# A change to a kernel

A Trainium2 kernel in Tile for eight cores. Each change is traced through the code before it is run; then its result is given, and at the end why.

## The inputs

From the reference program:

~~~python
kernel_name = 'mk_flamingo_gated_d1_seqx_r8_c4bdaf'
~~~

The reference program's inputs, by name, type and shape, before any split over the cores:

~~~text
x: bfloat16 [64, 64, 128]
ctx_1024: bfloat16 [64, 64, 128]
g_xattn: bfloat16 [1]
g_ffn: bfloat16 [1]
L0_ffn_shared_w1: bfloat16 [512, 128]
L0_ffn_shared_w2: bfloat16 [128, 512]
L0_ffn_experts_w1: bfloat16 [8, 512, 128]
L0_ffn_experts_w2: bfloat16 [8, 128, 512]
L0_ffn_gate_w: bfloat16 [8, 128]
~~~

## The kernel

This version passes the check below.

~~~python
import concourse.bass as bass
import concourse.tile as tile
from concourse import mybir
from concourse.replica_groups import get_dma_mask_from_physical, logical_to_physical_core_id
from concourse.libnrt import PhysicalAddress
F32 = mybir.dt.float32
BF16 = mybir.dt.bfloat16
ALU = mybir.AluOpType
ACT = mybir.ActivationFunctionType
ENG = mybir.EngineType
P = 128
TOK = 512
GROUPS = ((0, 1), (P, 2), (3 * P, 1))
NG = len(GROUPS)
NE = 8
NX = NE + 1
QUAD = 4
HID = 512
NJ = HID // P
LAG = 3
EPS = 1e-5
BATCH = 64
def input_shard_spec():
    return {
        "x": (("core_a", "core_b", "hbm"), None, None),
        "ctx_1024": (("core_a", "core_b", "hbm"), None, None),
        "L0_ffn_experts_w1": (("core_b", "hbm"), None, None),
        "L0_ffn_experts_w2": (("core_b", "hbm"), None, None),
    }
def place(k, ab):
    return 1 + ab if k == 0 else 3 + (QUAD - 1) * ab + k - 1
COLUMN = {place(k, ab): 2 * k + ab for k in range(QUAD) for ab in range(2)}
def kernel(tc, ins, outs):
    nc = tc.nc
    with (
        tc.sbuf_pool(name="const", bufs=1) as const,
        tc.sbuf_pool(name="work", bufs=1) as work,
        tc.sbuf_pool(name="hp", bufs=4) as hp,
        tc.psum_pool(name="pup", bufs=4) as pup,
        tc.psum_pool(name="pdn", bufs=2) as pdn,
        tc.psum_pool(name="ptr", bufs=2) as ptr,
    ):
        wT = [const.tile([P, 2, NJ, P], BF16, name=f"wT{e}") for e in range(NX)]
        recv = [work.tile([P, 8, nb, P], BF16, name=f"recv{g}") for g, (_, nb) in enumerate(GROUPS)]
        res = [work.tile([P, nb, P], BF16, name=f"res{g}") for g, (_, nb) in enumerate(GROUPS)]
        with tc.collective(replica_groups=[list(range(8))],
                           shared_outs=[r[:] for r in recv] + [w[:] for w in wT[3:]],
                           sems=2 * NG + 2 * QUAD) as cc:
            with tc.manual_schedule(engines={ENG.PE, ENG.Activation, ENG.DVE, ENG.Pool, ENG.SP}):
                body(tc, nc, cc, ins, outs[0], const, work, hp, pup, pdn, ptr, wT, recv, res)
def body(tc, nc, cc, ins, out, const, work, hp, pup, pdn, ptr, wT, recv, res):
    def tokens(name, g):
        lo, nb = GROUPS[g]
        return ins[name].rearrange("b s d -> (b s) d")[lo:lo + nb * P].rearrange("(p b) d -> p b d", b=nb)
    xt = [work.tile([P, nb, P], BF16, name=f"xt{g}") for g, (_, nb) in enumerate(GROUPS)]
    kt = [work.tile([P, nb, P], BF16, name=f"kt{g}") for g, (_, nb) in enumerate(GROUPS)]
    w1 = [const.tile([P, NJ, P], BF16, name=f"w1_{e}") for e in range(3)]
    w2 = [const.tile([P, HID], BF16, name=f"w2_{e}") for e in range(3)]
    gx = const.tile([P, 1], BF16, name="gx")
    gf = const.tile([P, 1], BF16, name="gf")
    gwt = const.tile([NE, P], BF16, name="gwt")
    ew1 = ins["L0_ffn_experts_w1"].rearrange("e (p j) d -> e p j d", j=NJ)
    ew2 = ins["L0_ffn_experts_w2"]
    nc.sync.dma_start(out=xt[0][:], in_=tokens("x", 0))
    nc.scalar.dma_start(out=kt[0][:], in_=tokens("ctx_1024", 0))
    nc.scalar.dma_start(out=kt[1][:], in_=tokens("ctx_1024", 1))
    nc.scalar.dma_start(out=xt[1][:], in_=tokens("x", 1))
    nc.sync.dma_start(out=w1[1][:], in_=ew1[0])
    nc.sync.dma_start(out=w1[0][:], in_=ins["L0_ffn_shared_w1"].rearrange("(p j) d -> p j d", j=NJ))
    nc.sync.dma_start(out=w2[1][:], in_=ew2[0])
    nc.sync.dma_start(out=w2[0][:], in_=ins["L0_ffn_shared_w2"][:, :])
    nc.sync.dma_start(out=gwt[:], in_=ins["L0_ffn_gate_w"][:, :])
    nc.sync.dma_start(out=w1[2][:], in_=ew1[1])
    nc.sync.dma_start(out=w2[2][:], in_=ew2[1])
    nc.sync.dma_start(out=gf[:], in_=ins["g_ffn"][:].partition_broadcast(P))
    nc.sync.dma_start(out=xt[2][:], in_=tokens("x", 2))
    nc.sync.dma_start(out=kt[2][:], in_=tokens("ctx_1024", 2))
    ident = const.tile([P, P], BF16, name="ident")
    perm = const.tile([NE, NE], BF16, name="perm")
    perms = const.tile([NE, 2 * NE], BF16, name="perms")
    mhalf = const.tile([P, 2], F32, name="mhalf")
    tg = const.tile([P, 4], F32, name="tg")
    masks = {nb: const.tile([P, nb, nb, P], F32, name=f"mask{nb}") for nb in (1, 2)}
    zero = const.tile([P, P], BF16, name="zero")
    nc.vector.memset(ident[:], 0.0)
    nc.vector.memset(zero[:], 0.0)
    nc.gpsimd.affine_select(out=ident[:], in_=ident[:], compare_op=ALU.not_equal, fill=1.0,
                            base=0, pattern=[[-1, P]], channel_multiplier=1)
    nc.vector.memset(mhalf[:], -0.5)
    for nb in (1, 2):
        m, n = masks[nb], BATCH // nb
        nc.vector.memset(m[:], 0.0)
        for k in range(P // n):
            nc.vector.memset(m[k * n:k * n + n, :, :, k * n:k * n + n], 1.0)
    def triangle(nb):
        m = masks[nb]
        for b, c in ((0, slice(0, nb)), (1, slice(1, 2)), (1, slice(0, 1))):
            n = c.stop - c.start
            if b < nb:
                nc.gpsimd.affine_select(out=m[:, b, c], in_=m[:, b, c],
                                        compare_op=ALU.is_gt if (b, c.start) == (1, 0) else ALU.is_ge, fill=0.0,
                                        base=0, pattern=([[0, n]] if n > 1 else []) + [[1, P]],
                                        channel_multiplier=-1)
    triangle(1)
    nc.gpsimd.dma_start(out=gx[:], in_=ins["g_xattn"][:].partition_broadcast(P))
    nc.scalar.preload_act_table(ACT.Silu)
    st = {}
    both = lambda f: [f(g, nb) for g, (_, nb) in enumerate(GROUPS)]
    kT = both(lambda g, nb: work.tile([P, nb, P], BF16, name=f"kT{g}"))
    q = both(lambda g, nb: work.tile([P, nb, P], BF16, name=f"q{g}"))
    pT = both(lambda g, nb: work.tile([P, nb, nb, P], BF16, name=f"pT{g}"))
    x1 = both(lambda g, nb: work.tile([P, nb, P], F32, name=f"x1_{g}"))
    xn = both(lambda g, nb: work.tile([P, nb, P], BF16, name=f"xn{g}"))
    xT = both(lambda g, nb: work.tile([P, nb, P], BF16, name=f"xT{g}"))
    acc = both(lambda g, nb: work.tile([P, nb, P], F32, name=f"acc{g}"))
    gates = both(lambda g, nb: work.tile([P, nb, NE], F32, name=f"gates{g}"))
    tiles = lambda g: range(GROUPS[g][1])
    sps, aps, gtmp = {}, {}, {}
    def copy(eng, dst, src):
        (eng.copy if eng is nc.scalar else eng.tensor_copy)(dst, src)
    def stats(src, g, tag):
        nb = GROUPS[g][1]
        s6 = work.tile([P, nb, 6], F32, name=f"s6{tag}{g}")
        mv = work.tile([P, nb, 2], F32, name=f"mv{tag}{g}")
        rs = work.tile([P, nb], F32, name=f"rs{tag}{g}")
        for b in tiles(g):
            nc.vector.bn_stats(s6[:, b], src[:, b])
        for b in tiles(g):
            nc.vector.bn_aggr(mv[:, b], s6[:, b])
        nc.vector.tensor_scalar(rs[:], mv[:, :, 1], EPS, None, ALU.add)
        nc.gpsimd.tensor_tensor(rs[:], rs[:], mhalf[:, 0:nb], ALU.pow)
        st[tag, g] = mv, rs
    def norm(dst, src, g, tag, eng):
        mv, rs = st[tag, g]
        for b in tiles(g):
            eng.tensor_scalar(dst[:, b], src[:, b], mv[:, b, 0:1], rs[:, b:b + 1], ALU.subtract, ALU.mult)
    def warm(n):
        wps = pdn.tile([P, P], F32, name="dps")
        for _ in range(n):
            nc.tensor.matmul(wps[:], lhsT=zero[:], rhs=zero[:], start=True, stop=True)
    def prep(e, which, eng):
        tps = ptr.tile([P, NJ, P], BF16, name="tps")
        src = w1[e] if which == 0 else w2[e].rearrange("d (p j) -> d j p", j=NJ)
        for j in range(NJ):
            nc.tensor.transpose(tps[:, j], src[:, j], ident[:])
        copy(eng, wT[e][:, which], tps[:])
    def keys(g, eng):
        kps = ptr.tile([P, GROUPS[g][1], P], BF16, name="tps")
        for b in tiles(g):
            nc.tensor.transpose(kps[:, b], kt[g][:, b], ident[:])
        copy(eng, kT[g][:], kps[:])
    def scores(g):
        nb = GROUPS[g][1]
        sps[g] = pup.tile([P, nb, nb, P], F32, name="ups")
        for b in tiles(g):
            nc.tensor.matmul(sps[g][:, b], lhsT=kT[g][:, b], rhs=kT[g][:], start=True, stop=True)
    def masked(g):
        nc.vector.tensor_tensor(pT[g][:], sps[g][:], masks[GROUPS[g][1]][:], ALU.mult)
    def attend(g):
        aps[g] = ptr.tile([P, GROUPS[g][1], P], F32, name="tps")
        for c in tiles(g):
            nc.tensor.matmul(aps[g][:, c], lhsT=ident[:], rhs=q[g][:, c], start=True, stop=False)
            for b in tiles(g):
                nc.tensor.matmul(aps[g][:, c], lhsT=pT[g][:, b, c], rhs=q[g][:, b],
                                 start=False, stop=(b == GROUPS[g][1] - 1))
    def residual(g):
        nc.vector.scalar_tensor_tensor(x1[g][:], aps[g][:], tg[:, 0:1], xt[g][:], ALU.mult, ALU.add)
    def transposed(g, eng):
        xps = ptr.tile([P, GROUPS[g][1], P], BF16, name="tps")
        for b in tiles(g):
            nc.tensor.transpose(xps[:, b], xn[g][:, b], ident[:])
        copy(eng, xT[g][:], xps[:])
    def gate_rows():
        gps = ptr.tile([P, NE], F32, name="tps")
        nc.tensor.matmul(gps[:], lhsT=gwt[:], rhs=perm[:], start=True, stop=True)
        gwT = const.tile([P, NE], BF16, name="gwT")
        nc.scalar.copy(gwT[:], gps[:])
        return gwT
    def top2(g):
        nb = GROUPS[g][1]
        lps = ptr.tile([P, nb, NE], F32, name="tps")
        for b in tiles(g):
            nc.tensor.matmul(lps[:, b], lhsT=xT[g][:, b], rhs=rows[0][:], start=True, stop=True)
        lg = work.tile([P, nb, NE], F32, name=f"lg{g}")
        m8 = work.tile([P, nb, 8], F32, name=f"m8{g}")
        df = work.tile([P, nb, 1], F32, name=f"df{g}")
        th = work.tile([P, nb, 1], F32, name=f"th{g}")
        nc.vector.tensor_copy(lg[:], lps[:])
        for b in tiles(g):
            nc.vector.max(m8[:, b], lg[:, b])
        nc.vector.tensor_tensor(df[:], m8[:, :, 0:1], m8[:, :, 1:2], ALU.subtract)
        nc.scalar.activation(th[:], df[:], ACT.Tanh, scale=0.5)
        gtmp[g] = lg, m8, th
    def softmax2(g):
        lg, m8, th = gtmp[g]
        nb = GROUPS[g][1]
        ga = work.tile([P, nb, 1], F32, name=f"ga{g}")
        gb = work.tile([P, nb, 1], F32, name=f"gb{g}")
        t1 = work.tile([P, nb, NE], F32, name=f"t1{g}")
        t2 = work.tile([P, nb, NE], F32, name=f"t2{g}")
        v = nc.vector
        v.tensor_scalar(ga[:], th[:], tg[:, 1:2], None, ALU.mult)
        v.tensor_scalar(gb[:], th[:], tg[:, 3:4], tg[:, 2:3], ALU.mult, ALU.add)
        for b in tiles(g):
            v.tensor_scalar(t1[:, b], lg[:, b], m8[:, b, 0:1], ga[:, b], ALU.is_ge, ALU.mult)
            v.tensor_scalar(t2[:, b], lg[:, b], m8[:, b, 1:2], gb[:, b], ALU.is_ge, ALU.mult)
        v.tensor_tensor(gates[g][:], t1[:], t2[:], ALU.add)
    def share(ab):
        for arm in tc.SwitchCoreId([ENG.Pool], n=128):
            rank = arm.logical % 8
            me = rank % QUAD
            phys = lambda r: logical_to_physical_core_id(arm.logical - rank + r)
            if ab == 0:
                nc.gpsimd.tensor_copy(perm[:], perms[:, 2 * me:2 * me + NE])
            for k in range(1, QUAD):
                there = phys(rank - me + (me - k) % QUAD)
                to = PhysicalAddress.from_phys(there, node_id=arm.node_id_4)
                cc.remote_dma(wT[place(k, ab)][:], wT[place(0, ab)][:], remote_sem=cc.sems[QUAD * ab + k],
                              pid=to.pnc, routing_id=to.rid,
                              dma_engine_mask=get_dma_mask_from_physical(phys(rank), there))
            for k in range(1, QUAD):
                mask = get_dma_mask_from_physical(phys(rank - me + (me + k) % QUAD), phys(rank))
                cc.wait_inc(cc.sems[QUAD * ab + k], bin(mask).count("1"), acquire=[wT[place(k, ab)][:]])
    warm(20)
    stats(xt[0], 0, "a")
    triangle(2)
    for k in range(2):
        nc.gpsimd.tensor_copy(perms[:, k * NE:(k + 1) * NE], ident[0:NE, 0:NE])
    keys(0, nc.vector)
    warm(4)
    scores(0)
    norm(q[0], xt[0], 0, "a", nc.vector)
    prep(1, 0, nc.scalar)
    nc.scalar.activation(tg[:, 0:1], gx[:], ACT.Tanh)
    masked(0)
    attend(0)
    residual(0)
    prep(0, 0, nc.scalar)
    prep(1, 1, nc.scalar)
    prep(0, 1, nc.scalar)
    stats(x1[0], 0, "b")
    keys(1, nc.scalar)
    stats(xt[1], 1, "a")
    share(0)
    norm(xn[0], x1[0], 0, "b", nc.vector)
    prep(2, 0, nc.scalar)
    scores(1)
    transposed(0, nc.vector)
    prep(2, 1, nc.scalar)
    share(1)
    norm(q[1], xt[1], 1, "a", nc.vector)
    masked(1)
    nc.scalar.activation(tg[:, 1:2], gf[:], ACT.Tanh)
    nc.vector.tensor_scalar(tg[:, 2:3], tg[:, 1:2], 0.5, None, ALU.mult)
    nc.vector.tensor_scalar(tg[:, 3:4], tg[:, 1:2], -0.5, None, ALU.mult)
    steps = []
    for g, (_, nb) in enumerate(GROUPS):
        steps += [(g, e, s) for e in range(NX) for s in range(nb)]
    first = [steps.index((g, 0, 0)) for g in range(NG)]
    hid, dps, rows = {}, {}, []
    def up(k):
        g, e, s = steps[k]
        nb = GROUPS[g][1]
        js = NJ // nb
        ups = pup.tile([P, js, nb * P], F32, name="ups")
        for j in range(js):
            nc.tensor.matmul(ups[:, j], lhsT=wT[e][:, 0, s * js + j], rhs=xT[g][:], start=True, stop=True)
        hid[k] = hp.tile([P, js, nb, P], BF16, name="hid")
        nc.scalar.activation(hid[k][:], ups[:], ACT.Silu)
    def down(k):
        g, e, s = steps[k]
        nb = GROUPS[g][1]
        js = NJ // nb
        if s == 0:
            dps[g, e] = [pdn.tile([P, nb, P], F32, name="dps")]
        d = dps[g, e][0]
        for b in tiles(g):
            for j in range(js):
                nc.tensor.matmul(d[:, b], lhsT=hid[k][:, j, b], rhs=wT[e][:, 1, s * js + j],
                                 start=(s == 0 and j == 0 and b == 0), stop=(s == nb - 1 and j == js - 1),
                                 skip_group_check=True)
        if s == nb - 1:
            for b in tiles(g):
                gate = tg[:, 1:2] if e == 0 else gates[g][:, b, COLUMN[e]:COLUMN[e] + 1]
                nc.vector.scalar_tensor_tensor(
                    (res if e == NX - 1 else acc)[g][:, b], d[:, b], gate,
                    (x1 if e == 0 else acc)[g][:, b], ALU.mult, ALU.add)
    def gated(g):
        top2(g)
        softmax2(g)
    hooks = {
        2: [lambda: rows.append(gate_rows()), lambda: gated(0)],
        3: [lambda: attend(1), lambda: residual(1)],
        4: [lambda: stats(x1[1], 1, "b"), lambda: norm(xn[1], x1[1], 1, "b", nc.vector)],
        8: [lambda: transposed(1, nc.scalar)],
        10: [lambda: gated(1)],
        11: [lambda: keys(2, nc.scalar), lambda: stats(xt[2], 2, "a")],
        12: [lambda: scores(2)],
        13: [lambda: norm(q[2], xt[2], 2, "a", nc.vector), lambda: masked(2)],
        15: [lambda: attend(2), lambda: residual(2)],
        16: [lambda: stats(x1[2], 2, "b")],
        18: [lambda: norm(xn[2], x1[2], 2, "b", nc.vector)],
        20: [lambda: transposed(2, nc.scalar)],
        23: [lambda: gated(2)],
    }
    for k in range(len(steps) + LAG):
        for f in hooks.get(k, ()):
            f()
        if k < len(steps):
            up(k)
        if k >= LAG:
            down(k - LAG)
            for g in range(NG):
                if k - LAG + 1 == (first[g + 1] if g + 1 < NG else len(steps)):
                    gather(tc, nc, cc, out, recv, res, g)
def gather(tc, nc, cc, out, recv, res, g):
    near, far = cc.sems[2 * QUAD + 2 * g:2 * QUAD + 2 * g + 2]
    lo, nb = GROUPS[g]
    ov = out.rearrange("b s d -> (b s) d").rearrange("(r t) d -> r t d", t=TOK)[:, lo:lo + nb * P]
    ov = ov.rearrange("r (p b) d -> p r b d", b=nb)
    for arm in tc.SwitchCoreId([ENG.Pool, ENG.SP], n=128):
        rank = arm.logical % 8
        phys = [logical_to_physical_core_id(arm.logical - rank + r) for r in range(8)]
        engines = [0] + [get_dma_mask_from_physical(phys[r], phys[0]) for r in range(1, 8)]
        count = [bin(m).count("1") for m in engines]
        if rank == 0:
            cc.wait_entry_barrier(synchronizes=[recv[g][:]])
            nc.sync.dma_start(out=ov[:, 0], in_=res[g][:])
            cc.wait_inc(near, sum(count[1:4]), acquire=[recv[g][:, 1:4]])
            cc.wait_inc(far, sum(count[4:8]), acquire=[recv[g][:, 4:8]])
            nc.sync.dma_start(out=ov[:, 1:4], in_=recv[g][:, 1:4])
            nc.sync.dma_start(out=ov[:, 4:8], in_=recv[g][:, 4:8])
        else:
            root = PhysicalAddress.from_phys(phys[0], node_id=arm.node_id_4)
            cc.remote_dma(recv[g][:, rank], res[g][:], remote_sem=near if rank < 4 else far, pid=root.pnc,
                          routing_id=root.rid, dma_engine_mask=engines[rank])
~~~

## The check

Each version is built for the chip and then run in the instruction-level simulator with its race detector on. The run must end, and the outputs must be finite and agree with the reference within bounds. A version can fail by a data race, a semaphore race, a deadlock, NaN or inf, wrong values, a read of memory that it has not written, or a refusal by the build. The simulator fills memory that was never written with NaN and refuses most reads of bytes that still belong to an earlier tile. Tile gives a tile its slot at its first write; tiles of one tag take their slots in the order in which the code first writes them, while other ready work may be reordered; a deadlock over slots is found when the kernel is built.

## Change 1, to the kernel above

~~~diff
--- before.py
+++ after.py
@@ -127,8 +127,7 @@
             nc.vector.bn_stats(s6[:, b], src[:, b])
         for b in tiles(g):
             nc.vector.bn_aggr(mv[:, b], s6[:, b])
-        nc.vector.tensor_scalar(rs[:], mv[:, :, 1], EPS, None, ALU.add)
-        nc.gpsimd.tensor_tensor(rs[:], rs[:], mhalf[:, 0:nb], ALU.pow)
+        nc.gpsimd.tensor_scalar(rs[:], mv[:, :, 1], EPS, -0.5, ALU.add, ALU.pow)
         st[tag, g] = mv, rs
     def norm(dst, src, g, tag, eng):
         mv, rs = st[tag, g]
~~~

### Trace

1. The diff has one hunk, in `stats`. It removes `nc.vector.tensor_scalar(rs[:], mv[:, :, 1], EPS, None, ALU.add)` and `nc.gpsimd.tensor_tensor(rs[:], rs[:], mhalf[:, 0:nb], ALU.pow)`. It adds `nc.gpsimd.tensor_scalar(rs[:], mv[:, :, 1], EPS, -0.5, ALU.add, ALU.pow)`. The buffers are `mv` [P, nb, 2], `rs` [P, nb] and `mhalf` [P, 2], all F32. No PSUM bank, semaphore argument or pool tag changes.

2. Is the arithmetic the same? The old pair gives `rs = mv[:, :, 1] + EPS`, then `rs ** -0.5`. The new line applies op0 `ALU.add` with 1e-5 and op1 `ALU.pow` with -0.5, in that order. For a variance of 1.0 both give about 0.999995. The passing `v.tensor_scalar(gb[:], th[:], tg[:, 3:4], tg[:, 2:3], ALU.mult, ALU.add)` shows the same argument order: first scalar with first op, second with second. The exponent reaches pow as the right operand, as `mhalf` did. The base is nonnegative variance plus a positive EPS, so no NaN arises from a negative base.

3. Do shapes match? For g=0, nb=1: `mv[:, :, 1]` is [128, 1], and `rs` is [128, 1]. For g=1, nb=2: the input is [128, 2] with a step of two F32 elements, 8 bytes; the output is [128, 2] with unit step. For g=2, nb=1 again. The Trainium skill's GPSIMD page puts its slow-read cliff above an 8-byte step, and that concerns speed. Every start is a multiple of four bytes.

4. Who writes the bytes before the first read? `nc.vector.bn_aggr(mv[:, b], s6[:, b])` writes both columns of each `mv[:, b]`, for b=0 when nb=1 and b=0,1 when nb=2. The new Pool instruction reads column 1 after that. Earlier the VectorE add read `mv` behind `bn_aggr` on one engine; now the edge crosses from VectorE to Pool. Tile derives it from the access to tile `mv`, as it derived the old `rs` edge from VectorE to Pool. The new instruction is the first write of `rs`, reads none of its old bytes, and covers it whole.

5. Is the reader still ordered? `norm` runs `eng.tensor_scalar(..., mv[:, b, 0:1], rs[:, b:b + 1], ...)` with `eng` equal to `nc.vector` in each call. It needs the Pool result, the same edge as before. `mv` now has a Pool reader, but names such as `mva0`, `mvb0`, `mva1` are distinct and each is written once, so no later overwrite races with it.

6. Can the Pool order close a cycle? First trip: `stats(xt[0], 0, "a")` puts the instruction ahead of `triangle(2)`. Middle: `stats(x1[0], 0, "b")` and `stats(xt[1], 1, "a")` precede `share(0)`. Last: `stats(x1[2], 2, "b")` comes from hook 16, in group 1's steps, before the gather of group 1. The pow occupied each of these positions already. Its prerequisite was a VectorE add that itself needed `bn_aggr`; now it needs `bn_aggr` directly. No new upstream event is introduced.

7. Do the eight Pool cores matter? The predecessor and successor Pool instructions do not write `mv` or `rs`, and the operation stays within each partition. Tile derives the waits of the other Pool instructions from their own accesses, so no wait vital to another buffer goes with the removed pow.

8. Does the leftover `mhalf` cause trouble? It is still allocated and memset but has no reader. Space is unchanged, and an unread written tile leaves no uncovered read.

9. Is the instruction legal on Pool? Operands are in SBUF, F32, from partition 0, with two immediates, so the PSUM ban is not touched. `ALU.pow` on Pool is used by the removed tensor_tensor line, and the two-op form is used on VectorE. The combination of tensor_scalar, pow and Pool occurs nowhere else in the code, and the use of an `mhalf` tile for a constant exponent hints that a scalar form may have been avoided. The Trainium skill does not say which ALU operations Pool accepts in tensor_scalar. The printed lines show no refusal, but this point remains the one open risk.

10. Weighing: data flow, values and queue order all hold. The riskiest new access is Pool's read of `mv[:, :, 1]`, closed by the tracked write in `nc.vector.bn_aggr(mv[:, b], s6[:, b])`. The forecast is a pass; a build refusal of the Pool pow form would be the first failure if there is one.

Verdict before the run: it passes the check (chance of passing: 60 in 100).

### Result

The version was refused by the build.

~~~text
AssertionError: tensor_scalar on nc.gpsimd: op0=add and op1=pow must each be one of bypass, add, subtract, mult, max, min, is_equal, is_gt, is_ge, is_le, is_lt, the Pool engine's TENSOR_SCALAR op set (neuron-cc: NCC_IXCG966 "Instruction engine check failed (Pool)"; a bit-vector op pair is a Vector-engine-only form there, NCC_IBIR766). not_equal and the bit-vector ops run on nc.vector.tensor_scalar; divide, pow, mod and abs_max on neither engine's tensor_scalar
~~~

## Trying a fix

Step 9 left this form open: the build refuses op1=pow in Pool's `tensor_scalar`, while op0=add is listed. VectorE's form excludes pow too. The repair must keep both operations on Pool, with pow in the already accepted `tensor_tensor` with `mhalf`; `stats` is the only such place.

~~~diff
--- before.py
+++ after.py
@@ -128,5 +128,6 @@
         for b in tiles(g):
             nc.vector.bn_aggr(mv[:, b], s6[:, b])
-        nc.gpsimd.tensor_scalar(rs[:], mv[:, :, 1], EPS, -0.5, ALU.add, ALU.pow)
+        nc.gpsimd.tensor_scalar(rs[:], mv[:, :, 1], EPS, None, ALU.add)
+        nc.gpsimd.tensor_tensor(rs[:], rs[:], mhalf[:, 0:nb], ALU.pow)
         st[tag, g] = mv, rs
     def norm(dst, src, g, tag, eng):
~~~

Add is in the list for Pool's `tensor_scalar`, and the pow line is the one that passed before. The new edge is Pool to Pool through `rs`; Tile tracks it, and both instructions start at partition 0, so each core reads its own 16 partitions. No tile or semaphore count is added. The small remaining risk is a refusal of the strided input or of the single-op form on Pool. Chance of passing: 93 in 100.

The patched version passed the check.

The run confirms that the build accepts the add on Pool and that the outputs agree with the reference; the patched version was not run on a chip. The patch cures the fault. It gives up the single fused instruction but keeps `stats` free of the VectorE add. "The repair must keep both operations on Pool" follows from the change's aim; the message only bars pow from `tensor_scalar`. No other place needs mending.

## Why change 1 failed

The deciding rule is the build's: each op of a `tensor_scalar` is judged against the op set of that instruction on that engine, and the message sets no condition on the operands. The first call, `stats(xt[0], 0, "a")`, already emits the refused form, so shapes and group play no part. Before the change, `tensor_scalar` did only the add, and the exponent came from a tile filled with -0.5 through `tensor_tensor`, another instruction form.

On a chip. The build refuses this version, so no program exists and nothing reaches a chip.

The trace in hindsight. Step 9 reached the right place and then left it open. It noted that tensor_scalar, pow and Pool meet "nowhere else in the code" and that the `mhalf` tile hints that a scalar form was avoided, yet it fell back on "The printed lines show no refusal". It took support from `ALU.pow` in the removed tensor_tensor and from two-op tensor_scalar calls on VectorE. Neither shows that pow is legal in Pool's tensor_scalar: the first is another instruction, the second another engine and other ops.

The printed evidence pointed toward a refusal: a [P, 2] tile was allocated and memset only to carry a constant, beside an add whose second scalar was `None`. The op set itself is printed only in the message, so the code gave grounds for forecasting a refusal without proof. Step 10 named a build refusal as the first possible failure, but its forecast of a pass was wrong.

The pass of the patched version bears out the move of the add to Pool, with its read of `mv[:, :, 1]` there, as steps 3 and 4 held. Steps 2 to 7 hold, but none of them bears on the refusal.

To carry over. When a change puts an op into a tensor_scalar or moves one to another engine, check each op against that instruction's own set on that engine; the message bars `pow` from tensor_scalar on `nc.gpsimd` and on `nc.vector` alike. `pow` in a Pool tensor_tensor does not carry over, and a constant held in a tile such as `mhalf` is a sign that the scalar form may be refused.
